# A change to a kernel

A Trainium2 kernel in Tile. Each change is traced through the code before it is run; then its result is given, and at the end why.

## The reference

~~~python
import numpy as np
import jax
import jax.numpy as jnp
def _softmax(x, axis=-1):
    return jax.nn.softmax(x, axis=axis)
def _gelu(x):
    return jax.nn.gelu(x, approximate=True)
def _silu(x):
    return jax.nn.silu(x)
def _sigmoid(x):
    return jax.nn.sigmoid(x)
def _layernorm(x, axis=-1, eps=1e-5):
    m = jnp.mean(x, axis=axis, keepdims=True)
    v = jnp.var(x, axis=axis, keepdims=True)
    return (x - m) / jnp.sqrt(v + eps)
def _scatter_add(tgt, idx, src, axis=0):
    return tgt.at[idx].add(src)
def _segment_sum(src, seg, n):
    return jax.ops.segment_sum(src, seg, n)
kernel_name = 'mk_adj_resnorm_d2_adj_128_08a8eb'
def setup_inputs(seed: int = 0):
    np.random.seed(seed)
    _w = jnp.asarray
    def _rec_inputs():
        import jax
        import jax.numpy as jnp
        _gk = jax.random.key(seed)
        x = -0.000929 + 1 * jax.random.normal(jax.random.fold_in(_gk, 1), (2708, 128), jnp.float32)
        _w = (1.0 + jnp.arange(2708, dtype=jnp.float32)) ** -0.5
        _w = _w / _w.mean()
        _pij = jnp.clip(0.00590842 * _w[:, None] * _w[None, :], 0.0, 1.0)
        _a = jax.random.uniform(jax.random.fold_in(_gk, 2), (2708, 2708)) < _pij
        _af = _a.astype(jnp.float32)
        adj = _af
        return x, adj
    x, adj = _rec_inputs()
    def _L0_gnn_setup():
        import jax, jax.numpy as jnp
        import numpy as np
        N, D = (8192, 128)
        EDGE_PROB = 0.005
        COS_EPS = 1e-08
        key = jax.random.key(seed)
        kx, ka = jax.random.split(key)
        x = jax.random.normal(kx, (N, D), dtype=jnp.float32)
        adj = (jax.random.uniform(ka, (N, N)) < EDGE_PROB).astype(jnp.float32)
        return {'t': jnp.float32(0.0), 'x': x, 'adj': adj, 'alpha': jnp.float32(0.5), 'beta': jnp.float32(1.0)}
    _L0_gnn_all = _L0_gnn_setup()
    _L0_gnn_in = {k: v for k, v in _L0_gnn_all.items() if k in ('t', 'alpha', 'beta', )}
    del _L0_gnn_all
    def _L1_gnn_setup():
        import jax, jax.numpy as jnp
        import numpy as np
        N_NODE = 4096
        N_FEA_IN = 128
        N_FEA_OUT = 128
        key = jax.random.key(seed)
        k_x, k_a, k_w, k_att = jax.random.split(key, 4)
        stdv_w = 1.0 / np.sqrt(N_FEA_OUT)
        stdv_a = 1.0 / np.sqrt(2 * N_FEA_OUT)
        X = jax.random.normal(k_x, (N_NODE, N_FEA_IN), dtype=jnp.float32)
        A = jax.random.uniform(k_a, (N_NODE, N_NODE), dtype=jnp.float32)
        W = jax.random.uniform(k_w, (N_FEA_IN, N_FEA_OUT), minval=-stdv_w, maxval=stdv_w, dtype=jnp.float32)
        a = jax.random.uniform(k_att, (1, 2 * N_FEA_OUT), minval=-stdv_a, maxval=stdv_a, dtype=jnp.float32)
        return {'X': X, 'A': A, 'W': W, 'a': a}
    _L1_gnn_all = _L1_gnn_setup()
    _L1_gnn_in = {k: v for k, v in _L1_gnn_all.items() if k in ('W', 'a', )}
    del _L1_gnn_all
    return {
        "x": x,
        "adj": adj,
        "L0_gnn_t": _L0_gnn_in["t"],
        "L0_gnn_alpha": _L0_gnn_in["alpha"],
        "L0_gnn_beta": _L0_gnn_in["beta"],
        "L1_gnn_W": _L1_gnn_in["W"],
        "L1_gnn_a": _L1_gnn_in["a"],
    }
def reference(x, adj, L0_gnn_t, L0_gnn_alpha, L0_gnn_beta, L1_gnn_W, L1_gnn_a):
    import jax
    import jax.numpy as jnp
    def _L0_gnn_ref(t, x, adj, alpha, beta):
        import jax, jax.numpy as jnp
        import numpy as np
        N, D = (8192, 128)
        EDGE_PROB = 0.005
        COS_EPS = 1e-08
        deg = jnp.clip(adj.sum(axis=1), 1.0)
        dis = deg ** (-0.5)
        adj_norm = dis[:, None] * adj * dis[None, :]
        diffusion = adj_norm @ x - x
        norms = jnp.maximum(jnp.linalg.norm(x, axis=-1), COS_EPS)
        sim = x @ x.T / (norms[:, None] * norms[None, :])
        attn = jax.nn.softmax(beta * sim * adj, axis=1)
        attn = jax.lax.stop_gradient(attn)
        return diffusion + jax.nn.sigmoid(alpha) * (attn @ x - x)
    def _L1_gnn_ref(X, A, W, a):
        import jax, jax.numpy as jnp
        import numpy as np
        N_NODE = 4096
        N_FEA_IN = 128
        N_FEA_OUT = 128
        XW = jnp.matmul(X, W)
        f = W.shape[1]
        s_col = jnp.matmul(XW, a[0, :f])
        s_row = jnp.matmul(XW, a[0, f:])
        Z1 = jax.nn.leaky_relu(s_row[:, None] + s_col[None, :], negative_slope=0.01)
        den = jnp.exp(Z1)
        num = jnp.matmul(A, den)
        att = jnp.where(num != 0, den / jnp.where(num != 0, num, 1.0), 0.0)
        H = jnp.matmul(A, jnp.matmul(att, XW))
        return H
    x = _layernorm(x + _L0_gnn_ref(L0_gnn_t, x, adj, L0_gnn_alpha, L0_gnn_beta), axis=-1)
    x = _layernorm(x + _L1_gnn_ref(x, adj, L1_gnn_W, L1_gnn_a), axis=-1)
    return x
_drawn_inputs = setup_inputs
def setup_inputs(seed=0):
    import zlib
    import numpy as np
    out = dict(_drawn_inputs(seed))
    spreads = {}
    factors = {}
    for name, (base, spread) in spreads.items():
        noise = np.random.default_rng([zlib.crc32(name.encode()), seed]).standard_normal(out[name].shape)
        drawn = base * np.exp(spread * noise) if base else spread * noise
        out[name] = jnp.asarray(drawn.astype(out[name].dtype))
    for name, factor in factors.items():
        out[name] = (out[name] * factor).astype(out[name].dtype)
    return out
~~~

## The kernel

This version passes the check below. Parts that the changes do not touch are left out, as marked.

~~~python
from contextlib import ExitStack
import concourse.bass as bass
import concourse.tile as tile
from concourse import mybir
from concourse.bass import ts
from concourse.masks import make_identity
from concourse._compat import with_exitstack
F32 = mybir.dt.float32
AF = mybir.ActivationFunctionType
ALU = mybir.AluOpType
AX = mybir.AxisListType
PSUM = bass.MemoryType.PSUM
P = 128
N = 2708
D = 128
NB = (N + P - 1) // P
NP = NB * P
LAST = N - (NB - 1) * P
SW = 512
NS = (N + SW - 1) // SW
LN_EPS = 1e-5
LEAK = 0.01
FAR = -1e30
# ... lines 24 to 30 stand in the diff
LIMIT = 16.0
STEEP = 30.0
@with_exitstack
def grouped(
    ctx: ExitStack,
    tc: tile.TileContext,
    x: bass.AP,
    adj: bass.AP,
    adj_t: bass.AP,
    alpha: bass.AP,
    beta: bass.AP,
    w: bass.AP,
    a_t: bass.AP,
    xw_d: bass.AP,
    g_d: bass.AP,
    out: bass.AP,
):
    nc = tc.nc
    def pool(name, bufs=1, space=None, side="left", stack=ctx):
        kw = {"space": space} if space else {}
        return stack.enter_context(
            tc.tile_pool(name=name, bufs=bufs, side=side, reuse_waits="tile", **kw)
# ... lines 53 to 55 left out
    def width(s):
        return min(SW, N - s * SW)
# ... lines 58 to 68 left out
    for b0, b1 in parts:
        nc.sync.dma_start(x_sb[:, b0:b1, :], x_rows[:, b0:b1, :])
    ident = const.tile([P, P], F32, name="ident")
    make_identity(nc, ident)
# ... lines 73 to 81 left out
    nc.scalar.dma_start(beta_sb, beta.to_broadcast([P, 1]))
    gentle = const.tile([P, 1], F32, name="gentle")
    nc.vector.tensor_scalar(gentle, beta_sb, STEEP, -STEEP, ALU.min, ALU.max)
    sig = const.tile([P, 1], F32, name="sig")
    nc.scalar.dma_start(sig, alpha.to_broadcast([P, 1]))
    nc.scalar.activation(sig, sig, AF.Exp, scale=-1.0)
    nc.vector.tensor_scalar(sig, sig, 1.0, None, ALU.add)
    nc.vector.reciprocal(sig, sig)
    wa_bc = const.tile([P, 2, P], F32, name="wa_bc")
    def counted(name, pattern, base, step, size):
        t = const.tile([P, size], F32, name=name)
        nc.gpsimd.iota(
            t, pattern, base=base, channel_multiplier=step,
# ... lines 95 to 101 stand in the diff
    nc.vector.tensor_scalar(pad, node, N - 0.5, 1e6, ALU.is_gt, ALU.mult)
    from_n = const.tile([P, NB], F32, name="from_n")
    nc.vector.tensor_scalar(from_n, node, float(-N), None, ALU.add)
    after_node = const.tile([P, 2], F32, name="after_node")
    nc.vector.tensor_scalar(after_node, node[:, 0:2], 1.0, None, ALU.add)
    after = const.tile([P, P], F32, name="after")
    nc.gpsimd.affine_select(
        out=after, in_=ones, compare_op=ALU.is_gt, fill=0.0, base=0,
        pattern=[[1, P]], channel_multiplier=-1,
    )
    going = const.tile([P, NG, NB], F32, name="going")
    nc.gpsimd.memset(going, 1.0)
    nc.gpsimd.memset(going[:, :, 0], 0.0)
    row0, row1, rest, head = (
        const.tile([P, 1], F32, name=n) for n in ("row0", "row1", "rest", "head")
    )
    nc.vector.tensor_scalar(row0, node[:, 0:1], 0.0, None, ALU.is_equal)
    nc.vector.tensor_scalar(row1, node[:, 0:1], 1.0, None, ALU.is_equal)
    nc.vector.tensor_scalar(rest, node[:, 0:1], 1.5, None, ALU.is_gt)
    nc.vector.tensor_scalar(head, node[:, 0:1], 1.5, None, ALU.is_lt)
    four = const.tile([P, 32], F32, name="four")
    nc.vector.tensor_reduce(four, ident.rearrange("p (q g) -> p g q", q=4), AX.X, ALU.add)
    floor = const.tile([P, 1], F32, name="floor")
    nc.vector.tensor_scalar(floor, node[:, 0:1], 1.0, 0.25, ALU.is_equal, ALU.mult)
    for q in range(1, 4):
        at = small.tile([P, 1], F32, tag="at", name="at")
        nc.vector.tensor_scalar(
            at, node[:, 0:1], 32.0 * q + 1, 0.25, ALU.is_equal, ALU.mult
        )
        nc.vector.tensor_tensor(floor, floor, at, ALU.add)
# ... lines 132 to 134 left out
    cnt = const.tile([P, NS, 2, 2], F32, name="cnt")
# ... lines 136 to 138 left out
    def pinned(engine, op, *args, **kwargs):
        with ExitStack() as e:
            if engine in latest:
                e.enter_context(tc.issue_after(latest[engine].ins))
            latest[engine] = op(*args, **kwargs)
    strict = []
    def mm(op, *args, **kwargs):
        if strict:
            pinned("PE", op, *args, **kwargs)
        else:
            op(*args, **kwargs)
    def dve(op, *args, **kwargs):
        if strict:
            pinned("DVE", getattr(nc.vector, op), *args, **kwargs)
        else:
            getattr(nc.vector, op)(*args, **kwargs)
    def over(t, m, n):
        return t.unsqueeze(2).to_broadcast([P, m, n])
    def along(t, m, n):
        return t.unsqueeze(1).to_broadcast([P, m, n])
    def to_rows(acc, v, nb, ps):
        t = lp.tile([P, SW], F32, tag="to_rows", name="tr_sb", bufs=2)
        if v < nb * P:
            nc.gpsimd.memset(t[:, v : nb * P], 0.0)
        nc.scalar.copy(t[:, :v], acc[:, :v])
        rows = ps.tile([P, SW // P, P], F32, tag="tp", name="tr_ps")
        for b in range(nb):
            mm(nc.tensor.transpose, rows[:, b, :], t[:, ts(b, P)], ident)
        return rows
    def layernorm_stats(h, nb):
# ... lines 169 to 174 left out
        nc.scalar.activation(rstd[:, :nb], mv[:, :nb, 1], AF.Sqrt, bias=eps)
        dve("reciprocal", rstd[:, :nb], rstd[:, :nb])
        return mv, rstd
    def normalized(dst, h, mv, rstd, b, r=P):
        dve(
            "tensor_scalar", dst[:r], h[:r, b, :], mv[:r, b, 0:1], rstd[:r, b : b + 1],
            ALU.subtract, ALU.mult,
# ... lines 182 to 184 left out
    def load_strip(s, pl, pieces=2):
        v = width(s)
        t = pl.tile([P, NB, v if s == NS - 1 else SW], F32, tag="strip", name=f"strip{s}")
        src = adj_t[:, s * SW : s * SW + v].rearrange("(b p) i -> p b i", p=P)
        for k in range(pieces):
            h0, h1 = NB * k // pieces, NB * (k + 1) // pieces
            nc.sync.dma_start(t[:, h0:h1, :v], src[:, h0:h1, :])
# ... lines 192 to 199 left out
    with ExitStack() as es:
# ... lines 201 to 209 left out
        ss = small.tile([P, NB], F32, tag="ss", name="ss", bufs=1)
        strips[order[0]] = load_strip(order[0], strip_a, 4)
        for b0, b1 in parts:
            xs, r = x_sb[:, b0:b1, :], ss[:, b0:b1]
            nc.vector.tensor_tensor(xn[:, b0:b1, :], xs, xs, ALU.mult)
            nc.vector.tensor_reduce(r, xn[:, b0:b1, :], AX.X, ALU.add)
# ... lines 216 to 218 left out
            nc.vector.tensor_tensor(
                xn[:, b0:b1, :], xs, r.unsqueeze(2).to_broadcast([P, b1 - b0, D]), ALU.mult
            )
        for s in range(NS):
            nb = blocks(s)
            tp = ps_tp.tile([P, SW // P, P], F32, tag="tp", name="xn_ps")
            for b in range(nb):
                nc.tensor.transpose(tp[:, b, :], xn[:, s * 4 + b, :], ident)
# ... lines 227 to 230 left out
        def degree(ib):
            z = pn.tile([P, NB * P], F32, tag="row", name="row")
            nc.sync.dma_start(z[:, :N], adj[ts(ib, P), :])
            nc.scalar.activation(
                z[:, :N], z[:, :N], AF.Copy, accum_out=deg[:, ib : ib + 1]
            )
        def attended(s, acc, total):
            v, nb = width(s), blocks(s)
            sums = ps_tp.tile([P, SW // P, P], F32, tag="tp", name="sums")
            for b in range(nb):
                nc.tensor.matmul(
                    sums[:, b, 0:1], total[:, ts(b, P)], ones[:, 0:1], start=True, stop=True
# ... lines 243 to 246 left out
            rows = to_rows(acc, v, nb, ps_tp)
# ... lines 248 to 253 left out
        wt_ps = ps_mm.tile([P, SW], F32, tag="mm", name="wt_ps")
# ... lines 255 to 257 left out
        wa_ps = ps_mm.tile([P, SW], F32, tag="mm", name="wa_ps")
# ... lines 259 to 263 left out
        spread_ps = ps_mm.tile([P, SW], F32, tag="mm", name="spread_ps")
# ... lines 265 to 286 left out
        for n, s in enumerate(order):
# ... lines 288 to 298 left out
            for jb in range(NB):
                sim = ps_mm.tile([P, SW], F32, tag="mm", name="sim")
# ... lines 301 to 328 left out
                if n == NS - 1 and jb in (15, 18, 20, 21):
                    b0 = 0 if jb == 15 else scaled
# ... lines 331 to 356 left out
    def total_early(kb):
        a = nat.tile([P, KEPT * SW], F32, tag="nat", name="nat")
        nc.gpsimd.dma_start(a, adj_t[ts(kb, P), : KEPT * SW])
        for q in range(4):
            mm(
# ... lines 362 to 364 left out
                tile_position=(0, 32 * q), skip_group_check=True,
            )
    def total_kept(kb):
        for q in range(NS - KEPT):
            s = KEPT + q
            mm(
# ... lines 371 to 373 left out
                tile_position=(0, 32 * q), skip_group_check=True,
# ... lines 375 to 384 left out
    def fill(pattern):
        for c in pattern:
            f, kb = (kept if c == "k" else others).pop(0)
            f(kb)
    nxt_b = late.tile([P, Q], F32, name="nxt_b")
    def spread_out(t, n):
        ps = ps_acc.tile([P, SW], F32, tag="acc", name="spread_ps")
        for c in range(n):
            mm(
                nc.tensor.matmul, ps[:, ts(c, P)], t[:, c : c + 1].to_broadcast([P, P]),
                ident, start=True, stop=True,
            )
        return ps
    def reached(ct_ps):
        nxt = small.tile([P, 2], F32, tag="nxt", name="nxt")
        for h in range(2):
            more = work2.tile([P, SW], F32, tag="junk", name="more")[:, :Q]
            dve("tensor_scalar", more, ct_ps[:, :Q], ct[:, h : h + 1], None, ALU.subtract)
            dve(
                "scalar_tensor_tensor", more, ct_ps[:, Q:], ct[:, 2 + h : 3 + h], more,
                ALU.subtract, ALU.max,
            )
            fits = work2.tile([P, SW], F32, tag="junk", name="fits")[:, :Q]
            dve(
                "tensor_scalar", fits, more, G + 0.5, 0.0, ALU.is_lt, ALU.add,
# ... lines 410 to 415 left out
    for s in range(NS):
        v, nb = width(s), blocks(s)
        if 2 <= s + 1 < NS - 1:
# ... lines 419 to 431 left out
        if s == NS - 1:
            strict.append(s)
        rows = to_rows(acc, v, nb, ps_tp)
        h = work2.tile([P, SW // P, D], F32, tag="h", name="h")
        for b in range(nb):
            ib = s * 4 + b
            dve(
                "scalar_tensor_tensor", h[:, b, :], rows[:, b, :], dis[:, ib : ib + 1], att[:, ib, :],
                ALU.mult, ALU.add,
# ... lines 441 to 446 left out
        if strict:
            fill("ekkk")
        tp = ps_tp.tile([P, SW // P, P], F32, tag="tp", name="x1_ps")
        for b in range(nb):
            mm(nc.tensor.transpose, tp[:, b, :], x1[:, s * 4 + b, :], ident)
# ... lines 452 to 457 left out
        for k, lim, op in ((1, ntheta, ALU.is_ge), (0, theta, ALU.is_le)):
            pb = ps_mm.tile([P, SW], F32, tag="mm", name="sb_ps")
            mm(
# ... lines 461 to 464 left out
            pbs.append(pb)
        if strict:
            dve("tensor_reduce", ct, cnt.rearrange("p s k h -> p (k h) s"), AX.X, ALU.add)
            fill("k")
            ct_ps = spread_out(ct, 4)
            fill("k")
        nc.scalar.activation(sr_b[:, cols], pbs[0][:, :wide], AF.Copy, scale=1.0 - LEAK)
        for pb, dst in zip(pbs, (sr_p, sc_p)):
            for b in range(nb):
                ib = s * 4 + b
                junk = work2.tile([P, P], F32, tag="picked", name="picked", bufs=2)
                dve(
                    "scalar_tensor_tensor", junk, pb[:, ts(b, P)], 1.0, ident, ALU.mult,
# ... lines 478 to 481 left out
        nc.scalar.activation(e2_p[:, mine], low[:, mine], AF.Exp, scale=LEAK)
# ... lines 483 to 486 left out
        pn = ps_mm.tile([P, SW // P, D], F32, tag="mm", name="xw_ps")
        for b in range(nb):
            mm(
                nc.tensor.matmul, pn[:, b, :], x1_t[:, ts(b, P)], w_sb,
# ... lines 491 to 493 left out
        if strict:
            nc.scalar.copy(xw[:, :nb, :], pn[:, :nb, :])
# ... lines 496 to 505 left out
    fill("kekkekkekkekkk")
# ... lines 507 to 512 left out
    tmp = pool("tmp", side="right", stack=sort)
    ps_x = pool("ps_x", 2, PSUM, stack=sort)
    e1_p = tab.tile([P, NB], F32, name="e1_p")
    nc.scalar.activation(e1_p, low, AF.Exp)
    vk = tmp.tile([P, NB], F32, name="vk")
    dve("scalar_tensor_tensor", vk, sr_p, -1.0, pad, ALU.mult, ALU.add)
    vj = tmp.tile([P, NB], F32, name="vj")
    dve("tensor_tensor", vj, sc_p, pad, ALU.add)
    back = tab.tile([P, NB], F32, name="back")
    dve("tensor_tensor", back, live, e2_p, ALU.mult)
    ons = {"k": (3, None), "j": (2, None)}
    for name, (m, _) in ons.items():
        t = tmp.tile([P, m, NB, 32], F32, name=name + "_ons")
        nc.gpsimd.memset(t[:, :, :, NG:], 0.0)
        ons[name] = t
    ends = tmp.tile([P, NG], F32, name="ends")
    dve("tensor_copy", ends[:, 0:1], nxt_b[:, 0:1])
    for g in range(1, NG):
        junk = tmp.tile([P, Q], F32, tag="more", name="junk")
        dve(
# ... lines 533 to 539 stand in the diff
            "tensor_scalar", hit, ends, after_node[:, h : h + 1], theta[:, h : h + 1],
            ALU.is_equal, ALU.mult,
        )
        mm(
            nc.tensor.matmul, thr_ps[:, :NG], ones, hit, start=(h == 0), stop=(h == 1)
        )
    fill("kkk")
    thr = tmp.tile([P, NG + 1], F32, name="thr")
    nc.gpsimd.memset(thr[:, 0:1], -1e9)
    dve("tensor_copy", thr[:, 1:], thr_ps[:, :NG])
    def beyond(name, v):
        gt = tmp.tile([P, NG + 1, NB], F32, name=name + "_gt")
        dve("tensor_tensor", gt, along(v, NG + 1, NB), over(thr, NG + 1, NB), ALU.is_gt)
        return gt
    def grouped_by(name, gt):
        hot = tmp.tile([P, NG, NB], F32, name=name + "_hot")
        dve("tensor_tensor", hot, gt[:, :NG, :], gt[:, 1:, :], ALU.subtract)
        run = tmp.tile([P, NG, NB], F32, name=name + "_run")
        dve(
            "tensor_tensor_scan",
            run.rearrange("p g b -> p (g b)"), going.rearrange("p g b -> p (g b)"),
            hot.rearrange("p g b -> p (g b)"), 0.0, ALU.mult, ALU.add,
        )
        of = tab.tile([P, NG], F32, name=name + "_of")
        dve("tensor_copy", of, run[:, :, NB - 1])
        ahead = ps_x.tile([P, SW], F32, tag="ahead", name="ahead", bufs=2)
        mm(nc.tensor.matmul, ahead[:, :NG], after, of, start=True, stop=True)
# ... lines 567 to 580 stand in the diff
            dve(
                "tensor_tensor", onp, over(at[:, b0:b1], b1 - b0, P),
                along(col, b1 - b0, P), ALU.is_equal,
            )
            halves += [onp[:, b, :] for b in range(b1 - b0)]
        return halves
    def valued(name, k, hot, val):
        for b in range(NB):
# ... lines 589 to 621 stand in the diff
        return idx
    k_gt = beyond("k", vk)
    k_hot, k_run, k_ahead, k_of = grouped_by("k", k_gt)
    valued("k", 1, k_hot, e1_p)
    valued("k", 2, k_hot, e2_p)
# ... lines 627 to 638 stand in the diff
            out=ring[g % RING][P - G :, :],
            out_offset=None,
            in_=adj_t[:, :],
            in_offset=bass.IndirectOffsetOnAxis(ap=k_no[:G, g : g + 1], axis=0),
            bounds_check=NP - 1,
            oob_is_err=False,
        )
    def gather_xw(g):
        nc.gpsimd.indirect_dma_start(
            out=xws[:, g, :],
            out_offset=None,
            in_=xw_d[:, :],
            in_offset=bass.IndirectOffsetOnAxis(ap=j_no[:, g : g + 1], axis=0),
            bounds_check=NP - 1,
            oob_is_err=False,
        )
    j_onp = placed("j", j_hot, j_run, j_ahead)
    carried = tmp.tile([P, 2, SW], F32, name="carried")
    for r0, r1, k, c in ((0, P, 0, early), (0, 64, 1, SW), (64, 96, 1, width(NS - 1))):
# ... lines 658 to 663 left out
    ring_p = pool("ring", stack=l1)
    xws = ring_p.tile([P, NG, D], F32, name="xws")
    ring = [ring_p.tile([P, N], F32, name=f"ring{k}") for k in range(RING)]
    for q in range(4):
        nc.sync.dma_start(
            ring[0][:2, q * early : (q + 1) * early],
            carried[32 * q : 32 * q + 2, 0, :early],
        )
    for q in range(NS - KEPT):
        s = KEPT + q
        nc.sync.dma_start(
# ... lines 675 to 687 stand in the diff
    g_s = tab.tile([P, NG], F32, name="g_s")
    nc.scalar.activation(g_s, c_s, AF.Exp)
    j_no = rows_of_table("j", j_tab, P)
    nc_s = tab.tile([P, NG], F32, name="nc_s")
# ... lines 692 to 698 stand in the diff
    dve("tensor_scalar", g_r[:NG], g_ps[:NG, :P], LIMIT, -LIMIT, ALU.min, ALU.max)
    nc.scalar.activation(g_r[:NG], g_r[:NG], AF.Exp, scale=1.0 - LEAK)
    nc.sync.dma_start(g_d, g_r[:NG, 2:])
    sort.close()
    flow = pool("flow", stack=main)
    m_p = pool("m_p", side="right", stack=l1)
    tails = flow.tile([P, NG, N - TAIL], F32, name="tails")
    ps_num = pool("ps_num", 3, PSUM, stack=l1)
# ... lines 707 to 813 stand in the diff
    mt = turn.tile([P, NB * P], F32, tag="t", name="mt")
    nc.gpsimd.memset(mt[:, N:], 0.0)
    for s, i0, i1 in strips_m:
        eng = nc.vector.tensor_copy if s % 2 else nc.scalar.copy
        eng(mt[:, i0:i1], accs[s][:, : i1 - i0])
    def rows_of(t, b0, n):
        rows = ps_num.tile([P, SW // P, P], F32, tag="num", name="rows")
        for b in range(n):
            nc.tensor.transpose(rows[:, b, :], t[:, ts(b, P)], ident)
        return rows
    for b0 in range(0, NB, 4):
        n = min(4, NB - b0)
        rows = rows_of(mt[:, b0 * P :], b0, n)
        nc.vector.tensor_tensor(
            m_sb[:, b0 : b0 + n, :], rows[:, :n, :], over(back[:, b0 : b0 + n], n, D), ALU.mult
# ... lines 829 to 832 left out
    lens_ps = ps_num.tile([P, SW], F32, tag="num", name="lens_ps")
    nc.tensor.matmul(lens_ps[:, : 2 * NG], ones, lens, start=True, stop=True)
    no = tab.tile([P, 4], F32, name="no")
    nc.vector.tensor_reduce(no[:, 0:1], lens_ps[:, : 2 * NG], AX.X, ALU.max)
    nc.vector.tensor_scalar(no[:, 0:1], no[:, 0:1], G + 0.5, None, ALU.is_gt)
    nc.vector.tensor_reduce(no[:, 1:2], lens_ps[:, NG : 2 * NG], AX.X, ALU.add)
    nc.vector.tensor_scalar(no[:, 1:2], no[:, 1:2], float(N), None, ALU.not_equal)
    wild = tab.tile([P, 3], F32, name="wild")
    for k, src in enumerate((sr_p, sc_p)):
        nc.vector.tensor_reduce(
            wild[:, k : k + 1], src, AX.X, ALU.max, apply_absolute_value=True
        )
    nc.vector.tensor_scalar(wild[:, 2:3], beta_sb, LIMIT / STEEP, None, ALU.mult)
    nc.vector.tensor_reduce(
        no[:, 2:3], wild, AX.X, ALU.max, apply_absolute_value=True
    )
    nc.vector.tensor_scalar(no[:, 2:3], no[:, 2:3], LIMIT, None, ALU.is_gt)
    nc.vector.tensor_reduce(no[:, 3:4], no[:, :3], AX.X, ALU.add)
    no_ps = ps_num.tile([P, SW], F32, tag="num", name="no_ps")
    nc.tensor.matmul(no_ps[:, 0:1], ones, no[:, 3:4], start=True, stop=True)
    odd = late.tile([P, 1], mybir.dt.int32, name="odd")
    nc.vector.tensor_scalar(odd, no_ps[:, 0:1], 0.5, None, ALU.is_gt)
    hp = pool("hp", stack=l1)
    k = NG
    def rows_at(kb, n, p0, p1):
        return adj_t[kb * P : (kb + n) * P, p0:p1].rearrange("(b p) i -> p b i", p=P)
    last = hp.tile([P, NB, N - TAIL], F32, name="last")
    nc.gpsimd.dma_start(last, rows_at(0, NB, TAIL, N))
    for p0, p1 in PARTS:
        w_ = p1 - p0
        hs = [(h, h + min(SW, w_ - h)) for h in range(0, w_, SW)]
        hacc = [ps_m.tile([P, SW], F32, tag="m", name="h_acc") for _ in hs]
        step = 2048 // w_
        for kb in range(0, NB, step) if p0 < TAIL else (0,):
            n = min(step, NB - kb)
            if p0 < TAIL:
                a = ring[k % RING][:, : n * w_].rearrange("p (b i) -> p b i", b=n)
                k += 1
                nc.sync.dma_start(a, rows_at(kb, n, p0, p1))
            else:
                a, n = last, NB
            for b in range(n):
                for acc, (h0, h1) in zip(hacc, hs):
# ... lines 876 to 880 left out
        ib = p0 // P
# ... lines 882 to 884 left out
        for acc, (h0, h1) in zip(hacc, hs):
            nc.scalar.copy(ht[:, h0:h1], acc[:, : h1 - h0])
        hh = hp.tile([P, 8, D], F32, tag="hh", name="hh")
        for b0 in range(0, nb, 4):
            n = min(4, nb - b0)
            rows = rows_of(ht[:, b0 * P :], b0, n)
            nc.vector.tensor_tensor(
                hh[:, b0 : b0 + n, :], rows[:, :n, :], x1[:, ib + b0 : ib + b0 + n, :], ALU.add
            )
        mv, rstd = layernorm_stats(hh, nb)
        for b in range(nb):
            normalized(hh[:, b, :], hh, mv, rstd, b)
        full = min(nb, N // P - ib)
        nc.scalar.dma_start(
            out[p0 : p0 + full * P, :].rearrange("(b p) d -> p b d", p=P), hh[:, :full, :]
        )
        if full < nb:
            nc.scalar.dma_start(out[p0 + full * P : N, :], hh[:LAST, full, :])
    l1.close()
    return nc.values_load(odd[0:1, 0:1], min_val=0, max_val=1)
@with_exitstack
def general(
    ctx: ExitStack,
    tc: tile.TileContext,
    x: bass.AP,
    adj: bass.AP,
    adj_t: bass.AP,
    alpha: bass.AP,
    beta: bass.AP,
    w: bass.AP,
    a_t: bass.AP,
    out: bass.AP,
):
    nc = tc.nc
    const = ctx.enter_context(tc.tile_pool(name="const", bufs=1))
    work = ctx.enter_context(tc.tile_pool(name="work", bufs=2))
    small = ctx.enter_context(tc.tile_pool(name="small", bufs=4))
    strip_a = ctx.enter_context(tc.tile_pool(name="strip_a", bufs=1))
    ps_mm = ctx.enter_context(tc.tile_pool(name="ps_mm", bufs=3, space=PSUM))
    ps_acc = ctx.enter_context(tc.tile_pool(name="ps_acc", bufs=2, space=PSUM))
    ps_tp = ctx.enter_context(tc.tile_pool(name="ps_tp", bufs=3, space=PSUM))
    def width(s):
        return min(SW, N - s * SW)
# ... lines 928 to 931 left out
    ident = const.tile([P, P], F32, name="ident")
    make_identity(nc, ident)
# ... lines 934 to 940 left out
    nc.scalar.dma_start(beta_sb, beta.to_broadcast([P, 1]))
    sig = const.tile([P, 1], F32, name="sig")
    nc.scalar.dma_start(sig, alpha.to_broadcast([P, 1]))
    nc.scalar.activation(sig, sig, AF.Exp, scale=-1.0)
    nc.vector.tensor_scalar(sig, sig, 1.0, None, ALU.add)
    nc.vector.reciprocal(sig, sig)
    a_bc = const.tile([P, 2, P], F32, name="a_bc")
    nc.vector.tensor_copy(a_bc, a_sb.unsqueeze(2).to_broadcast([P, 2, P]))
    att = const.tile([P, NB, D], F32, tag="att_den", name="att", bufs=2)
# ... lines 950 to 954 left out
    def strip(s):
        if s not in strips:
# ... lines 957 to 962 left out
            src = adj_t[:, s * SW : s * SW + v].rearrange("(b p) i -> p b i", p=P)
            h = NB // 2
            nc.sync.dma_start(t[:, :h, :v], src[:, :h, :])
            nc.sync.dma_start(t[:, h:, :v], src[:, h:, :])
            strips[s] = t
        return strips[s]
    def to_rows(acc, v, nb):
        t = work.tile([P, SW], F32, tag="to_rows", name="tr_sb")
        if v < nb * P:
            nc.gpsimd.memset(t[:, v : nb * P], 0.0)
        nc.scalar.copy(t[:, :v], acc[:, :v])
        rows = ps_tp.tile([P, SW // P, P], F32, tag="tp", name="tr_ps")
        for b in range(nb):
            nc.tensor.transpose(rows[:, b, :], t[:, ts(b, P)], ident)
        return rows
    def layernorm_stats(h, nb):
# ... lines 979 to 984 left out
        nc.scalar.activation(rstd[:, :nb], mv[:, :nb, 1], AF.Sqrt, bias=eps)
# ... lines 986 to 989 left out
    with tc.tile_pool(name="pa", bufs=1) as pa, tc.tile_pool(
        name="pz", bufs=3
    ) as pz, tc.tile_pool(name="pt", bufs=2) as pt:
# ... lines 993 to 996 left out
        nc.vector.tensor_reduce(ss, xn, AX.X, ALU.add)
# ... lines 998 to 1000 left out
        nc.vector.tensor_tensor(
            xn, x_sb, ss.unsqueeze(2).to_broadcast([P, NB, D]), ALU.mult
        )
        for s in range(NS):
            nb = blocks(s)
            tp = ps_tp.tile([P, SW // P, P], F32, tag="tp", name="xn_ps")
            for b in range(nb):
                nc.tensor.transpose(tp[:, b, :], xn[:, s * 4 + b, :], ident)
# ... lines 1009 to 1012 left out
        for pr in range(NB // 2):
            p_t = pt.tile([P, NB, 2 * P], F32, tag="pT", name="p_t")
            rsum = small.tile([P, 2], F32, tag="rsum", name="rsum")
            for t in range(2):
                ib = 2 * pr + t
                z = pz.tile([P, NP], F32, tag="z", name="z")
                nc.sync.dma_start(z[:, :N], adj[ts(ib, P), :])
                nc.gpsimd.memset(z[:, N:], 0.0)
                nc.scalar.activation(
                    z[:, :N], z[:, :N], AF.Copy, accum_out=deg[:, ib : ib + 1]
                )
                for s in range(NS):
                    v = width(s)
                    sim = ps_mm.tile([P, SW], F32, tag="mm", name="sim")
                    nc.tensor.matmul(
                        sim[:, :v],
                        xn_t[:, ts(ib, P)],
# ... lines 1030 to 1038 left out
                nc.vector.tensor_reduce(nmax, z[:, :N], AX.X, ALU.max, negate=True)
                nc.scalar.activation(
                    z[:, :N], z[:, :N], AF.Exp, bias=nmax, accum_out=rsum[:, t : t + 1]
                )
                for g in range(NS):
                    nb = blocks(g)
                    tp = ps_tp.tile([P, SW // P, P], F32, tag="tp", name="p_ps")
                    for b in range(nb):
                        nc.tensor.transpose(
                            tp[:, b, :], z[:, ts(g * 4 + b, P)], ident
# ... lines 1049 to 1063 left out
            rows = to_rows(acc, 2 * P, 2)
# ... lines 1065 to 1081 left out
    strip_pools.append(ctx.enter_context(tc.tile_pool(name="strip_b", bufs=1)))
    late = ctx.enter_context(tc.tile_pool(name="late", bufs=1))
# ... lines 1084 to 1094 left out
    for s in range(NS):
# ... lines 1096 to 1106 left out
        rows = to_rows(acc, v, nb)
# ... lines 1108 to 1130 left out
        pw = ps_mm.tile([P, SW], F32, tag="mm", name="xwt_ps")
# ... lines 1132 to 1134 left out
        pn = ps_mm.tile([P, SW // P, D], F32, tag="mm", name="xw_ps")
        for b in range(nb):
            nc.tensor.matmul(
                pn[:, b, :], x1_t[:, ts(b, P)], w_sb, start=True, stop=True
            )
        nc.vector.tensor_copy(xw[:, s * 4 : s * 4 + nb, :], pn[:, :nb, :])
        pp = ps_mm.tile([P, SW // P, 2], F32, tag="mm", name="s_ps")
        for b in range(nb):
            nc.tensor.matmul(
                pp[:, b, :], xw_t[:, ts(b, P)], a_sb, start=True, stop=True
# ... lines 1145 to 1150 left out
        for k, dst in ((0, sc_b), (1, sr_b)):
            pb = ps_mm.tile([P, SW], F32, tag="mm", name="sb_ps")
# ... lines 1153 to 1155 left out
            nc.scalar.copy(dst[:, s * SW : s * SW + v], pb[:, :v])
    m_sb = const.tile([P, NB, D], F32, tag="x_m", name="m_sb")
    def leaky_exp(t):
        nc.vector.scalar_tensor_tensor(t, t, LEAK, t, ALU.mult, ALU.max)
        nc.scalar.activation(t, t, AF.Exp)
    def den_columns(jb):
        t = const.tile([P, NB, P], F32, tag="att_den", name="den", bufs=2)
        nc.vector.tensor_tensor(
            t,
            sc_b[:, ts(jb, P)].unsqueeze(1).to_broadcast([P, NB, P]),
            sr_p.unsqueeze(2).to_broadcast([P, NB, P]),
            ALU.add,
# ... lines 1168 to 1170 left out
    def ratio(num, s, jb):
        v = width(s)
        n_sb = work2.tile([P, SW], F32, tag="n_sb", name="n_sb")[:, :v]
        nc.scalar.copy(n_sb, num[:, :v])
        d_t = work2.tile([P, SW], F32, tag="d_t", name="d_t")[:, :v]
        nc.vector.tensor_scalar(
            d_t, sr_b[:, s * SW : s * SW + v], sc_p[:, jb : jb + 1], None, ALU.add
# ... lines 1178 to 1180 left out
        nc.vector.scalar_tensor_tensor(
            rec, n_sb, 0.0, n_sb, ALU.is_equal, ALU.add
# ... lines 1183 to 1189 left out
    units = [(s, jb) for s in reversed(range(NS)) for jb in range(NB)]
    accs = {}
    def weigh(s, jb, r):
        v, nb = width(s), blocks(s)
        if jb == 0:
            accs[s] = ps_acc.tile([P, SW], F32, tag="acc", name="m_acc")
        nc.tensor.matmul(
            accs[s][:, :v], xw[:, jb, :], r, start=(jb == 0), stop=(jb == NB - 1)
        )
        if jb == NB - 1:
            rows = to_rows(accs.pop(s), v, nb)
            nc.vector.tensor_copy(m_sb[:, s * 4 : s * 4 + nb, :], rows[:, :nb, :])
    den = den_columns(0)
    waiting = None
    for n, (s, jb) in enumerate(units):
# ... lines 1205 to 1208 left out
        num = ps_mm.tile([P, SW], F32, tag="mm", name="num")
        for kb in range(NB):
            nc.tensor.matmul(
                num[:, :v],
# ... lines 1213 to 1219 left out
        if waiting is not None:
            weigh(*waiting)
        waiting = (s, jb, ratio(num, s, jb))
    weigh(*waiting)
    for s in range(NS):
# ... lines 1225 to 1235 left out
        rows = to_rows(acc, v, nb)
        h = work2.tile([P, SW // P, D], F32, tag="h", name="h1")
        nc.vector.tensor_tensor(
            h[:, :nb, :], rows[:, :nb, :], x1[:, s * 4 : s * 4 + nb, :], ALU.add
        )
        mv, rstd = layernorm_stats(h, nb)
        for b in range(nb):
            nc.vector.tensor_scalar(
                h[:, b, :], h[:, b, :], mv[:, b, 0:1], rstd[:, b : b + 1],
                ALU.subtract, ALU.mult,
# ... lines 1246 to 1252 left out
        if v > full * P:
            nc.scalar.dma_start(out[s * SW + full * P : N, :], h[: v - full * P, full, :])
def kernel(x, adj, L0_gnn_t, L0_gnn_alpha, L0_gnn_beta, L1_gnn_W, L1_gnn_a):
# ... lines 1256 to 1258 left out
    def padded(a):
        a = np.asarray(a)
        return np.concatenate([a, np.zeros((NP - N, a.shape[1]), a.dtype)], axis=0)
# ... lines 1262 to 1266 left out
        "in_beta": np.asarray(L0_gnn_beta).reshape(1, 1),
        "in_w": np.ascontiguousarray(L1_gnn_W),
        "in_a_t": np.ascontiguousarray(np.asarray(L1_gnn_a).reshape(2, D).T),
    }
    nc = bacc.Bacc("TRN2", target_bir_lowering=False, num_devices=1)
    args = [
        nc.dram_tensor(n, a.shape, mybir.dt.from_np(a.dtype), kind="ExternalInput").ap()
        for n, a in arrays.items()
    ]
    xw_d = nc.dram_tensor("xw_d", (NP, D), F32, kind="Internal").ap()
    g_d = nc.dram_tensor("g_d", (NG, G), F32, kind="Internal").ap()
    out = nc.dram_tensor("out_0", (N, D), F32, kind="ExternalOutput").ap()
    with tile.TileContext(nc) as tc:
        bad = grouped(tc, *args, xw_d, g_d, out)
        with tc.If(bad > 0):
            general(tc, *args, out)
    r = run_bass_kernel_spmd(nc, [arrays], core_ids=[0])
    return r.results[0]["out_0"]
~~~

## The check

Each version is built for the chip and then run in the instruction-level simulator with its race detector on. The run must end, and the outputs must be finite and agree with the reference within bounds. A version can fail by a data race, a semaphore race, a deadlock, NaN or inf, wrong values, a read of memory that it has not written, or a refusal by the build. The simulator fills memory that was never written with NaN and refuses most reads of bytes that still belong to an earlier tile. Tile gives a tile its slot at its first write; tiles of one tag take their slots in the order in which the code first writes them, while other ready work may be reordered; a deadlock over slots is found when the kernel is built. The race detector takes semaphore waits and drains, with what follows from them, as order. Queue order serves between TensorE's matmuls and transposes, except in the row-tile case below; on another engine it does not order a compute instruction's write after an earlier compute instruction's read, whatever the distance. It also counts as data races, when nothing orders them, two engines on one PSUM bank and 32-partition quadrant, reads included; two matmuls from different row tiles of one tiling mode into one bank and quadrant; and two Pool instructions in which different Q7 cores both read or both write the same 16 partitions, the cores being counted from each operand's start partition. A wait on an engine's compute instruction covers its earlier compute instructions. Most reads of SBUF or PSUM bytes last written under another tensor's name are refused, padding included.

## Change 1, to the kernel above

~~~diff
--- before.py
+++ after.py
@@ -24,7 +24,8 @@
 G = 126
 NG = 24
 Q = 256
-RING = 5
+RING = 4
+LAG = 3
 TAIL = (NS - 1) * SW
 PARTS = ((0, 1024), (1024, 2048), (2048, TAIL), (TAIL, N))
 KEPT = 3
@@ -95,7 +96,7 @@
             allow_small_or_imprecise_dtypes=True,
         )
         return t
-    col = counted("col", [[1, P]], 0, 0, P)
+    col = counted("col", [[1, P]], -1, 0, P)
     bound_no = counted("bound_no", [[1, Q]], 1, 0, Q)
     node = counted("node", [[P, NB]], 0, 1, NB)
     pad = const.tile([P, NB], F32, name="pad")
@@ -533,7 +534,7 @@
             "scalar_tensor_tensor", junk, bound_no, ends[:, g - 1 : g], nxt_b,
             ALU.is_equal, ALU.mult, accum_out=ends[:, g : g + 1],
         )
-    thr_ps = ps_x.tile([P, SW], F32, tag="x", name="thr_ps")
+    thr_ps = ps_x.tile([P, SW], F32, tag="x", name="thr_ps", bufs=2)
     for h in range(2):
         hit = tmp.tile([P, NG], F32, tag=f"hit{h}", name="hit")
         dve(
@@ -567,14 +568,14 @@
         return hot, run, ahead, of
     def placed(name, hot, run, ahead):
         dve(
-            "tensor_tensor", ons[name][:, 0, :, :NG], hot.rearrange("p g b -> p b g"),
-            over(from_n, NB, NG), ALU.mult,
+            "tensor_tensor", ons[name][:, 0, :, :NG].rearrange("p b g -> p g b"), hot,
+            along(from_n, NG, NB), ALU.mult,
         )
         dve("tensor_tensor", run, run, over(ahead[:, :NG], NG, NB), ALU.add)
-        dve("tensor_tensor", run, run, hot, ALU.mult)
+        own = tmp.tile([P, NB, NG], F32, tag="own", name=name + "_own")
+        dve("tensor_tensor", own.rearrange("p b g -> p g b"), run, hot, ALU.mult)
         at = tmp.tile([P, NB], F32, name=name + "_at")
-        dve("tensor_reduce", at, run.rearrange("p g b -> p b g"), AX.X, ALU.add)
-        dve("tensor_scalar", at, at, 1.0, None, ALU.add)
+        dve("tensor_reduce", at, own, AX.X, ALU.add)
         halves = []
         for b0, b1 in ((0, 12), (12, NB)):
             onp = tmp.tile([P, b1 - b0, P], F32, tag=f"onp{b0}", name=f"{name}_onp{b0}")
@@ -589,33 +590,31 @@
             nc.scalar.activation(
                 ons[name][:, k, b, :NG], hot[:, :, b], AF.Identity, scale=val[:, b : b + 1]
             )
-    tables = {
-        name: (
-            ps_x.tile([P, SW], F32, tag="x", name=name + "_tps"),
-            tmp.tile([P, 3, P], F32, name=name + "_t"),
-            ps_x.tile([P, SW], F32, tag="sel", name=name + "_sel", bufs=2),
-        )
-        for name in "kj"
-    }
-    def table(name, onp, v0, v1, p0=0):
-        ps, t, sel = tables[name]
-        for v in range(v0, v1):
-            for b in range(NB):
-                q = b % 4
-                mm(
-                    nc.tensor.matmul, ps[32 * q : 32 * q + 32, ts(v, P)],
-                    ons[name][:, v, b, :], onp[b], start=(b < 4), stop=(b + 4 >= NB),
-                    tile_position=(0, 32 * q), skip_group_check=True,
-                )
-        nc.scalar.copy(
-            t[:, v0:v1, :].rearrange("p v n -> p (v n)"), ps[:, v0 * P : v1 * P]
-        )
-        for v in range(v0, v1):
+    def table(name, onp, values, ps, p0=0, between=""):
+        t = tmp.tile([P, len(values), P], F32, name=f"{name}_t{values[0]}")
+        for b0 in range(0, NB, 4):
+            for v, o in zip(values, ps):
+                for b in range(b0, min(b0 + 4, NB)):
+                    q = b - b0
+                    mm(
+                        nc.tensor.matmul, o[32 * q : 32 * q + 32, :],
+                        ons[name][:, v, b, :], onp[b], start=(b < 4), stop=(b + 4 >= NB),
+                        tile_position=(0, 32 * q), skip_group_check=True,
+                    )
+        for n, o in enumerate(ps):
+            nc.scalar.copy(t[:, n, :], o)
+        fill(between)
+        sel = ps_x.tile([P, SW], F32, tag="sel", name=name + "_sel", bufs=2)
+        for n in range(len(values)):
             mm(
-                nc.tensor.matmul, sel[: P - p0, ts(v, NG)], t[:, v, p0:], four[:, :NG],
+                nc.tensor.matmul, sel[: P - p0, ts(n, NG)], t[:, n, p0:], four[:, :NG],
                 start=True, stop=True,
             )
-        return sel[:, : 3 * NG].rearrange("p (v n) -> p v n", n=NG)
+        return sel[:, : len(values) * NG].rearrange("p (v n) -> p v n", n=NG), t
+    def banks(*tags):
+        return [
+            ps_x.tile([P, SW], F32, tag=tag, name="tab_ps", bufs=2)[:, :P] for tag in tags
+        ]
     def rows_of_table(name, o, n):
         idx = tab.tile([P, NG], mybir.dt.uint32, name=name + "_no")
         dve("tensor_scalar", idx[:n], o[:n, 0, :], float(N), None, ALU.add)
@@ -627,12 +626,11 @@
     fill("ekkekkee")
     j_gt = beyond("j", vj)
     k_onp = placed("k", k_hot, k_run, k_ahead)
-    k_tab = table("k", k_onp, 0, 1, P - G)
+    k_tab, _ = table("k", k_onp, [0], banks("x"), P - G)
     j_hot, j_run, j_ahead, j_of = grouped_by("j", j_gt)
     k_no = rows_of_table("k", k_tab, G)
     valued("j", 1, j_hot, sc_p)
-    table("k", k_onp, 1, 3)
-    fill("eee")
+    k_tab, _ = table("k", k_onp, [1, 2], banks("x", "ahead"), between="eee")
     assert not kept and not others, (len(kept), len(others))
     def gather(g):
         nc.gpsimd.indirect_dma_start(
@@ -675,13 +673,13 @@
             ring[0][:2, s * SW : s * SW + width(s)],
             carried[32 * q : 32 * q + 2, 1, : width(s)],
         )
-    for g in range(RING):
+    for g in range(2):
         gather(g)
     kt = tab.tile([P, 2, NG], F32, name="kt")
-    dve("tensor_scalar", kt[:, 0, :], k_tab[:, 1, :], row0, None, ALU.add)
-    dve("tensor_scalar", kt[:, 1, :], k_tab[:, 2, :], row1, None, ALU.subtract)
+    dve("tensor_scalar", kt[:, 0, :], k_tab[:, 0, :], row0, None, ALU.add)
+    dve("tensor_scalar", kt[:, 1, :], k_tab[:, 1, :], row1, None, ALU.subtract)
     e1_s, e2_s = kt[:, 0, :], kt[:, 1, :]
-    j_tab = table("j", j_onp, 0, 2)
+    j_tab, j_t = table("j", j_onp, [0, 1], banks("x", "ahead"))
     c_s = tab.tile([P, NG], F32, name="c_s")
     dve("tensor_scalar", c_s, j_tab[:, 1, :], LIMIT, -LIMIT, ALU.min, ALU.max)
     dve("tensor_scalar", c_s, c_s, 1.0 - LEAK, None, ALU.mult)
@@ -692,7 +690,7 @@
     dve("tensor_scalar", nc_s, c_s, -1.0, None, ALU.mult)
     g_ps = ps_x.tile([P, SW], F32, tag="ahead", name="g_ps", bufs=2)
     mm(
-        nc.tensor.matmul, g_ps[:NG, :P], four[:, :NG], tables["j"][1][:, 1, :],
+        nc.tensor.matmul, g_ps[:NG, :P], four[:, :NG], j_t[:, 1, :],
         start=True, stop=True,
     )
     g_r = tmp.tile([P, P], F32, name="g_r")
@@ -707,107 +705,96 @@
     ps_m = pool("ps_m", 5, PSUM, stack=l1)
     m_sb = m_p.tile([P, NB, D], F32, name="m_sb")
     wt = m_p.tile([P, NG, P], F32, name="wt")
-    g_b = m_p.tile([P, NG, G], F32, name="g_b")
-    def weights(gs, g0, src):
-        for g in gs:
-            dve(
-                "tensor_scalar", wt[:, g, 2:], src[:, g - g0, :], e1_s[:, g : g + 1],
-                e2_s[:, g : g + 1], ALU.mult, ALU.subtract,
-            )
-        rows = wt[:, gs[0] : gs[-1] + 1, 2:]
-        dve("tensor_scalar", rows, rows, 0.0, None, ALU.max)
+    def weights(g, src):
+        pinned(
+            "ACT", nc.scalar.activation, wt[:, g, P - G :], src, AF.Relu,
+            bias=wt[:, g, 1:2], scale=e1_s[:, g : g + 1],
+        )
     gb_ps = ps_num.tile([P, SW], F32, tag="num", name="gb")
     gb = gb_ps[:, : 4 * G].rearrange("p (a b) -> p a b", b=G)
     for g in range(4):
         mm(
             nc.tensor.matmul, gb[:, g, :], g_s[:, g : g + 1].to_broadcast([P, P]),
-            ident[:, 2:], start=True, stop=True,
+            ident[:, P - G :], start=True, stop=True,
         )
     dve("tensor_copy", wt[:, :, 0], e1_s)
     dve("tensor_scalar", wt[:, :, 1], e2_s, -1.0, None, ALU.mult)
-    weights(range(1), 0, gb)
-    weights(range(1, 4), 0, gb)
+    for g in range(4):
+        weights(g, gb[:, g, :])
+        gather_xw(g)
+    for g in range(2, RING):
+        gather(g)
     nc.sync.dma_start(
-        g_b[:, 4:, :], g_d[4:, :].unsqueeze(0).to_broadcast([P, NG - 4, G])
+        wt[:, 4:, P - G :], g_d[4:, :].unsqueeze(0).to_broadcast([P, NG - 4, G])
     )
     strips_m = [(s, s * SW, s * SW + width(s)) for s in range(NS)]
     accs = [ps_m.tile([P, SW], F32, tag="m", name="m_acc") for _ in range(NS - 1)]
     half = 3 * SW
-    logs, nums = {}, {}
-    def log_of(g, i0, i1):
-        return tails[:, g, :] if i0 == TAIL else logs[g][:, i0:i1]
+    parts_m = ((0, half), (half, N))
+    qs = {}
     def multiply(g, s, i0, i1):
-        num = nums[g, s] = ps_num.tile([P, SW], F32, tag="num", name="num")
+        num = ps_num.tile([P, SW], F32, tag="num", name="num")
         mm(
             nc.tensor.matmul, num[:, : i1 - i0], wt[:, g, :], ring[g % RING][:, i0:i1],
             start=True, stop=True,
         )
-    def carry(g, s, i0, i1):
+        dve("tensor_copy", qs[g][:, i0:i1], num[:, : i1 - i0])
+    def carry(g, i0, i1):
         if g + 1 < NG:
-            dve(
-                "tensor_copy", ring[(g + 1) % RING][:2, i0:i1], nums[g, s][:2, : i1 - i0]
-            )
-    def log(g, s, i0, i1):
-        num = nums.pop((g, s))
-        pinned(
-            "ACT", nc.scalar.activation, log_of(g, i0, i1), num[:, : i1 - i0], AF.Ln,
-            bias=head, scale=rest,
-        )
+            dve("tensor_copy", ring[(g + 1) % RING][:2, i0:i1], qs[g][:2, i0:i1])
+    def log(g, i0, i1):
+        t = qs[g][:, i0:i1]
+        pinned("ACT", nc.scalar.activation, t, t, AF.Ln, bias=head, scale=rest)
     def divide(g, i0, i1):
-        t = log_of(g, i0, i1)
+        t = qs[g][:, i0:i1]
         dve(
             "scalar_tensor_tensor", t, sr_b[:, i0:i1], nc_s[:, g : g + 1], t,
             ALU.max, ALU.subtract,
         )
-        pinned("ACT", nc.scalar.activation, t, t, AF.Exp, bias=c_s[:, g : g + 1])
+    def power(g, i0, i1):
+        pinned(
+            "ACT", nc.scalar.activation, quotient(g, i0, i1), qs[g][:, i0:i1], AF.Exp,
+            bias=c_s[:, g : g + 1],
+        )
+    def quotient(g, i0, i1):
+        return tails[:, g, :] if i0 == TAIL else qs[g][:, i0:i1]
     def weigh(g, s, i0, i1):
         mm(
-            nc.tensor.matmul, accs[s][:, : i1 - i0], xws[:, g, :], log_of(g, i0, i1),
+            nc.tensor.matmul, accs[s][:, : i1 - i0], xws[:, g, :], quotient(g, i0, i1),
             start=(g == 0), stop=(g == NG - 1),
         )
-    ready = []
-    def some(n):
-        for _ in range(min(n, len(ready))):
-            weigh(*ready.pop(0))
-    gather_xw(0)
-    gather_xw(1)
-    pairs = [range(1)] + [range(g, min(NG, g + 2)) for g in range(1, NG, 2)]
-    work = [[(g, *m) for g in pair for m in strips_m] for pair in pairs]
-    for n, pair in enumerate(pairs):
-        for g in pair:
-            logs[g] = flow.tile([P, TAIL], F32, tag="q", name="q", bufs=4)
-        for k, item in enumerate(work[n]):
-            if n == 0 or k > 2:
-                multiply(*item)
-                carry(*item)
-            log(*item)
-            if k in (5, 9):
-                some(1)
-            if item[1] == NS - 1:
-                if item[0] + RING < NG:
-                    gather(item[0] + RING)
-                if item[0] + 2 < NG:
-                    gather_xw(item[0] + 2)
-        ahead = work[n + 1][:3] if n + 1 < len(work) else []
-        new = [item[0] for item in work[n + 1][::NS] if item[0] > 3] if ahead else []
-        if new:
-            weights(new, 0, g_b)
-        for item in ahead:
-            multiply(*item)
-        some(len(ready))
-        for g in pair:
-            divide(g, 0, half)
-            divide(g, half, TAIL)
-            divide(g, TAIL, N)
-        for item in ahead:
-            carry(*item)
-        ready = [item for item in work[n] if item[1] < NS - 1]
-        if ahead:
-            some(4)
-    accs.append(ps_num.tile([P, SW], F32, tag="num", name="m_tail"))
-    some(len(ready))
-    for g in range(NG):
-        weigh(g, *strips_m[-1])
+    def weigh_tails(gs):
+        for g in gs:
+            weigh(g, *strips_m[-1])
+    for step in range(NG + LAG):
+        g, before, first = step, step - 1, step - LAG
+        if g < NG:
+            qs[g] = flow.tile([P, N], F32, tag="q", name="q", bufs=LAG + 2)
+        for s, item in enumerate(strips_m):
+            if g < NG:
+                multiply(g, *item)
+                if item[2] == half or s == NS - 1:
+                    carry(g, *parts_m[s // 3])
+            if 0 <= before < NG and s in (1, 3):
+                divide(before, *parts_m[s // 2])
+            if first >= 0 and s < NS - 1:
+                weigh(first, *item)
+        if g < NG:
+            for i0, i1 in parts_m:
+                log(g, i0, i1)
+            if 4 <= g + LAG < NG:
+                weights(g + LAG, wt[:, g + LAG, P - G :])
+            if g + RING < NG:
+                gather(g + RING)
+            if g + 4 < NG:
+                gather_xw(g + 4)
+        if 0 <= before < NG:
+            for i0, i1 in (parts_m[0], (half, TAIL), (TAIL, N)):
+                power(before, i0, i1)
+        if step == NG:
+            accs.append(ps_num.tile([P, SW], F32, tag="num", name="m_tail"))
+            weigh_tails(range(4))
+    weigh_tails(range(4, NG))
     strict.clear()
     main.close()
     turn = pool("turn", stack=l1)
~~~

### Trace

1. Hunks in order.
 - `RING` goes 5 to 4, and `LAG = 3` is new.
 - `col` starts at -1.
 - `thr_ps` states `bufs=2`.
 - `placed` writes `ons` through a permuted view, adds the `own` tile and drops the `+1`.
 - `tables` goes: `table` takes PSUM tiles from `banks` (tags "x", "ahead") and calls `fill(between)` before `sel`.
 - The callers use new value indices, and `fill("eee")` moves into the second call.
 - Only gathers 0 and 1 come early.
 - `kt`, `j_tab` and `g_ps` follow the new indices.
 - The main loop is rewritten: `g_b` goes, `weights` moves to ScalarE, and `q` becomes [P, N] with 5 slots.

2. `col` and `at`. Formerly `at + 1` was compared with 0..127; now `at` is compared with -1..126. A first member has `at` = 1 and matches column 2 both times, which is `P - G`. A node in no group has `at` = 0 and matches column 1, but its `ons` row is zero in every group. The placement is the same. Any use of `col` in left-out lines cannot be seen.

3. Shapes in `placed`. `ons[:, 0, :, :NG]` viewed as "p g b" is [P, 24, 22], `hot` is [P, 24, 22], and `along(from_n, NG, NB)` is [P, 24, 22]. Each element is `hot[g, b] * from_n[b]`, as before. `own` is [P, 22, 24], written in full through its permuted view and then reduced over its innermost axis, giving `at` [P, 22]. The k and j `own` share one slot; j's first write waits only for k's `tensor_reduce`, which is earlier on the pinned DVE chain. `run` no longer receives the product, but after the add of `ahead` its printed reader is that product alone.

4. Accumulation groups in `table`. The values are now interleaved: for b0 = 0, v = 1 writes its bank's quadrants 0..3 with `start`, then v = 2 does so. Would one clear the other's bits? The Trainium skill's PSUM page says a first matmul clears its bank on the quadrants written. Each value now has its own tile, hence its own bank, so nothing is cleared across values. In a middle trip, b0 = 8, every start is False and each quadrant adds. The last trip, b0 = 20, covers b = 20, 21 in quadrants 0 and 1; b = 18, 19 set `stop` in quadrants 2 and 3. All four quadrants are written before `nc.scalar.copy(t[:, n, :], o)`. Only the column tile varies, with K = 128, so no different row tiles arise.

5. Slots in `ps_x`: x 2, ahead 2, sel 2, the same six banks.
 - x is first written by thr, k0, k1, j. The third takes thr's slot after the copy into `thr`; the fourth takes k0's after its ScalarE copy.
 - ahead runs k_ahead, j_ahead, k2, j second value, g_ps. k2 needs the add in `placed("k")`, already issued. The fourth needs the add in `placed("j")`, which stands before `table("j", ...)`. g_ps needs k2's copy.
 - sel runs k0, k12, j; j needs `k_no` computed, which is earlier.

 Each wait points backwards in code order, so no cycle forms. The fill between copy and `sel` consumes the same "eee" list, so the assertion's counts hold.

6. Indices. Values [1, 2] land in `sel` positions 0 and 1, and `kt` reads 0 and 1 over all P rows (p0 = 0). The first k table uses p0 = 2, so 126 rows, read as `o[:n, 0, :]` with n = G. For j, positions 0 and 1 are the node and `sc`; `j_t[:, 1, :]` feeds `g_ps`. All bytes read are written.

7. `weights`. Old: max(src*e1 - e2, 0). New: Relu(e1*src + `wt[:, g, 1:2]`), whose bias column is -e2, written by the `tensor_scalar` before the loop. For g = 0..3 the source is `gb`; its four matmuls finish before the reads, and 4*126 = 504 columns fit one bank. For g >= 4 the DMA fills `wt[:, 4:, 2:]` from `g_d`, and the activation works in place; columns 0 and 1 are untouched by it. The loop calls g + 3 from step 1 (4) to step 20 (23), so each group is converted once, before its matmul in program order.

8. Ring with four slots. Gathers 0, 1, then 2, 3; step g issues g + 4 into `ring[g % 4]` after the six matmuls of g. The last is step 19, group 23. Row 0..1 writes by `carry(g)` go to slot (g+1) % 4, whose earlier occupant g - 3 was read at step g - 3. `carry` fires at s = 2 for (0, 1536) and s = 5 for (1536, 2708), covering all columns. In step 0 rows 0..1 come from `carried`. The late use takes 2048 columns of a 2708-wide slot and restarts at k = 24. `gather_xw` runs 0..3, then 4..23.

9. The logarithm now works in place on `qs[g]`. Could `carry` read the logarithm instead of the sum? `carry` stands before `log` in step g, and both touch `qs[g][:2]`, so the tracked write-after-read holds `log` back. `divide(before)` at s = 1 and 3 covers both halves, after the log of the previous step; `power` splits at 1536 and 2560 and sends the tail into `tails[:, g, :]`, 148 columns. The bias `head` and scale `rest` still give Ln(1) in rows 0 and 1.

10. Lifetimes of `q`. Group g uses the slot of g - 5, whose last reader is `weigh` at step g - 2. Step 5 needs group 0, weighed at step 3. `weigh(first)` at step g reads group g - 3, whose `power` ran in step g - 2. The pinned DVE order is copies, carry, divide; `divide(g-1)` waits for a ScalarE log that waits only for step g - 1 copies. PE waits for a `num` slot freed by a DVE copy. No chain leads back to itself.

11. End of loop. At step 24 `power(23)` precedes `m_tail`, and tails 0..3 are weighed; steps 25 and 26 weigh groups 22 and 23 into accs 0..4; then tails 4..23 follow. `start` is g = 0 and `stop` g = 23 in each accumulator. `ps_num` has three banks and no more `num` writes, and 3 + 5 banks are unchanged.

12. Space. q grows from 4*10240 to 5*10832 (+13200); ring falls 10832 and `g_b` 12096, a net fall in the main loop. In `tmp`, tables fall from 3072 to 2560 and `own` adds 2112: +1600 per partition. The total there depends on left-out pools and cannot be formed.

13. The riskiest access is the in-place `log` against the two-row `carry` in `qs[g]`; it is closed by program order with tracked dependencies. The remaining doubts are the unseen room for 1600 bytes and hidden uses of `col`. The forecast is a pass.

Verdict before the run: it passes the check (chance of passing: 82 in 100).

### Result

The version passed the check. It also gave the right result on a Trainium2 chip.

## Why change 1 passed

A near version produced NaN or inf:

~~~text
NonfiniteError: dt.float32@q_3048_set+1536:[[2708, 128], [1, 1172]]_acted has 126 nonfinite elements, 0.0839910409556314%
~~~

From that version to this one (the hunks that bear on the fault; 4 others are left out):

~~~diff
--- before.py
+++ after.py
@@ -591,33 +591,29 @@
                 ons[name][:, k, b, :NG], hot[:, :, b], AF.Identity, scale=val[:, b : b + 1]
             )
-    tables = {
-        name: (
-            ps_x.tile([P, SW], F32, tag="x", name=name + "_tps"),
-            tmp.tile([P, 3, P], F32, name=name + "_t"),
-            ps_x.tile([P, SW], F32, tag="sel", name=name + "_sel", bufs=2),
-        )
-        for name in "kj"
-    }
-    def table(name, onp, v0, v1, p0=0, between=""):
-        ps, t, sel = tables[name]
-        halves = ((v, bs) for bs in (range(12), range(12, NB)) for v in range(v0, v1))
-        for v, bs in halves:
-            for b in bs:
-                q = b % 4
-                mm(
-                    nc.tensor.matmul, ps[32 * q : 32 * q + 32, ts(v, P)],
-                    ons[name][:, v, b, :], onp[b], start=(b < 4), stop=(b + 4 >= NB),
-                    tile_position=(0, 32 * q), skip_group_check=True,
-                )
-        nc.scalar.copy(
-            t[:, v0:v1, :].rearrange("p v n -> p (v n)"), ps[:, v0 * P : v1 * P]
-        )
+    def table(name, onp, values, ps, p0=0, between=""):
+        t = tmp.tile([P, len(values), P], F32, name=f"{name}_t{values[0]}")
+        for b0 in range(0, NB, 4):
+            for v, o in zip(values, ps):
+                for b in range(b0, min(b0 + 4, NB)):
+                    q = b - b0
+                    mm(
+                        nc.tensor.matmul, o[32 * q : 32 * q + 32, :],
+                        ons[name][:, v, b, :], onp[b], start=(b < 4), stop=(b + 4 >= NB),
+                        tile_position=(0, 32 * q), skip_group_check=True,
+                    )
+        for n, o in enumerate(ps):
+            nc.scalar.copy(t[:, n, :], o)
         fill(between)
-        for v in range(v0, v1):
+        sel = ps_x.tile([P, SW], F32, tag="sel", name=name + "_sel", bufs=2)
+        for n in range(len(values)):
             mm(
-                nc.tensor.matmul, sel[: P - p0, ts(v, NG)], t[:, v, p0:], four[:, :NG],
+                nc.tensor.matmul, sel[: P - p0, ts(n, NG)], t[:, n, p0:], four[:, :NG],
                 start=True, stop=True,
             )
-        return sel[:, : 3 * NG].rearrange("p (v n) -> p v n", n=NG)
+        return sel[:, : len(values) * NG].rearrange("p (v n) -> p v n", n=NG), t
+    def banks(*tags):
+        return [
+            ps_x.tile([P, SW], F32, tag=tag, name="tab_ps", bufs=2)[:, :P] for tag in tags
+        ]
     def rows_of_table(name, o, n):
         idx = tab.tile([P, NG], mybir.dt.uint32, name=name + "_no")
@@ -631,9 +627,9 @@
     j_gt = beyond("j", vj)
     k_onp = placed("k", k_hot, k_run, k_ahead)
-    k_tab = table("k", k_onp, 0, 1, P - G)
+    k_tab, _ = table("k", k_onp, [0], banks("x"), P - G)
     j_hot, j_run, j_ahead, j_of = grouped_by("j", j_gt)
     k_no = rows_of_table("k", k_tab, G)
     valued("j", 1, j_hot, sc_p)
-    table("k", k_onp, 1, 3, between="eee")
+    k_tab, _ = table("k", k_onp, [1, 2], banks("x", "ahead"), between="eee")
     assert not kept and not others, (len(kept), len(others))
     def gather(g):
@@ -681,8 +677,8 @@
         gather(g)
     kt = tab.tile([P, 2, NG], F32, name="kt")
-    dve("tensor_scalar", kt[:, 0, :], k_tab[:, 1, :], row0, None, ALU.add)
-    dve("tensor_scalar", kt[:, 1, :], k_tab[:, 2, :], row1, None, ALU.subtract)
+    dve("tensor_scalar", kt[:, 0, :], k_tab[:, 0, :], row0, None, ALU.add)
+    dve("tensor_scalar", kt[:, 1, :], k_tab[:, 1, :], row1, None, ALU.subtract)
     e1_s, e2_s = kt[:, 0, :], kt[:, 1, :]
-    j_tab = table("j", j_onp, 0, 2)
+    j_tab, j_t = table("j", j_onp, [0, 1], banks("x", "ahead"))
     c_s = tab.tile([P, NG], F32, name="c_s")
     dve("tensor_scalar", c_s, j_tab[:, 1, :], LIMIT, -LIMIT, ALU.min, ALU.max)
~~~

The place most easily broken is the accumulation order in `table`. Interleaving two values opens two accumulation groups at once in each quadrant. The Trainium skill's PSUM page gives the deciding rule: a first matmul clears the written-bits of its whole bank in the quadrants it writes, and a later matmul without that flag overwrites where the bit is clear.

Here `for v, o in zip(values, ps)` gives each value its own tile, and `banks("x", "ahead")` draws the tiles from separate banks, so no start reaches the other value's sums.

The near version wrote both values into one `ps`, at `ts(v, P)`, in the order v = 1 blocks 0 to 11, v = 2 blocks 0 to 11, then v = 1 blocks 12 to 21. The starts of v = 2 cleared v = 1's bits, so blocks 12 to 15 overwrote its sums in the four quadrants. `e1_s` lost members from blocks 0 to 11; with scale 0 and bias -e2, Relu gives weight 0. `wt[:, :, 0]` then adds nothing to the carried first row while `wt[:, :, 1]` still takes e2 from the second, so a later group's sum can reach 0.

The message names a piece of `q`, 1172 wide from 1536. That matches `log` on the second part. Its 126 elements are likely one column over the 126 group rows, Ln of 0. The kernel before the change had one bank too, but `for v in range(v0, v1)` outermost finished each value before the next started.

The trace in hindsight. The forecast was right. Step 4 decided it: separate banks for interleaved groups, exactly what the near version lacked. Step 13 ranked the in-place `log` as riskiest, but the near run points at step 4's place.

Step 10 is false in "waits only for step g - 1 copies": `log` also waits for `carry`, which reads `qs[g][:2]`, and is pinned behind earlier ScalarE work such as `power(g - 3)`. These all come earlier in the code, so the conclusion stands. Its DVE order "copies, carry, divide" is false too: the calls interleave, with `divide` at s = 1 and 3 and `carry` at s = 2 and 5; every wait still points backwards. Step 11 is false in "no more `num` writes": `rows_of`, `lens_ps` and `no_ps` use that tag later; only `multiply` has ended.

The pass settles the doubts about 1600 bytes in `tmp` and unseen uses of `col`, which rested on left-out lines.

To carry over. When matmul accumulation groups are interleaved on trn2, check that no group's first matmul with `start` set shares a bank and quadrant with another group that has begun and still has matmuls to add.
